# Layer-2 aggregation: PSUM layout of the per-tile message sums, and when the tensor engine issues their matmuls

A Trainium2 kernel in raw Bass, reviewed for correctness before it was run.

## The reference

~~~python
import numpy as np
import jax
import jax.numpy as jnp
def _softmax(x, axis=-1):
    return jax.nn.softmax(x, axis=axis)
def _gelu(x):
    return jax.nn.gelu(x, approximate=True)
def _silu(x):
    return jax.nn.silu(x)
def _sigmoid(x):
    return jax.nn.sigmoid(x)
def _layernorm(x, axis=-1, eps=1e-05):
    m = jnp.mean(x, axis=axis, keepdims=True)
    v = jnp.var(x, axis=axis, keepdims=True)
    return (x - m) / jnp.sqrt(v + eps)
def _scatter_add(tgt, idx, src, axis=0):
    return tgt.at[idx].add(src)
def _segment_sum(src, seg, n):
    return jax.ops.segment_sum(src, seg, n)
kernel_name = 'mk_gnn_ffn_d1_gnn_r64_79c2c3'
def setup_inputs(seed: int=0):
    np.random.seed(seed)
    _w = jnp.asarray
    def _rec_inputs():
        import jax
        import jax.numpy as jnp
        _gk = jax.random.key(seed)
        x = -8.776e-05 + 1 * jax.random.normal(jax.random.fold_in(_gk, 1), (20000, 256), jnp.float32)
        src = jax.random.randint(jax.random.fold_in(_gk, 2), (10000,), 0, 20000, jnp.int32)
        dst = jax.random.randint(jax.random.fold_in(_gk, 3), (10000,), 0, 20000, jnp.int32)
        _o = jnp.argsort(dst, stable=True)
        src = src[_o]
        dst = dst[_o]
        return (x, src, dst)
    x, src, dst = _rec_inputs()
    def _L0_gnn_setup():
        import jax, jax.numpy as jnp
        import numpy as np
        N = 20000
        E = 5000
        IN = 256
        HID = 512
        OUT = 256
        H = 4
        C1 = HID // 2 // H
        NEG_SLOPE = 0.2
        def gat_conv(x, src, dst, W, a_s, a_d, b, heads, ch):
            h = (x @ W).reshape(-1, heads, ch)
            al_s = jnp.einsum('nhc,hc->nh', h, a_s)
            al_d = jnp.einsum('nhc,hc->nh', h, a_d)
            e = jax.nn.leaky_relu(al_s[src] + al_d[dst], NEG_SLOPE)
            m = jax.ops.segment_max(e, dst, num_segments=N)
            ex = jnp.exp(e - m[dst])
            denom = jax.ops.segment_sum(ex, dst, num_segments=N)
            alpha = ex / denom[dst]
            out = jax.ops.segment_sum(alpha[:, :, None] * h[src], dst, num_segments=N)
            return out.reshape(-1, heads * ch) + b
        key = jax.random.key(seed)
        ks = jax.random.split(key, 10)
        s = 0.1
        return {'x': jax.random.normal(ks[0], (N, IN), jnp.float32), 'edge_index': jax.random.randint(ks[1], (2, E), 0, N, dtype=jnp.int64), 'W1': jax.random.normal(ks[2], (IN, H * C1), jnp.float32) * s, 'att_src1': jax.random.normal(ks[3], (H, C1), jnp.float32) * s, 'att_dst1': jax.random.normal(ks[4], (H, C1), jnp.float32) * s, 'b1': jax.random.normal(ks[5], (H * C1,), jnp.float32) * s, 'W2': jax.random.normal(ks[6], (H * C1, OUT), jnp.float32) * s, 'att_src2': jax.random.normal(ks[7], (1, OUT), jnp.float32) * s, 'att_dst2': jax.random.normal(ks[8], (1, OUT), jnp.float32) * s, 'b2': jax.random.normal(ks[9], (OUT,), jnp.float32) * s}
    _L0_gnn_all = _L0_gnn_setup()
    _L0_gnn_in = {k: v for k, v in _L0_gnn_all.items() if k in ('W1', 'att_src1', 'att_dst1', 'b1', 'W2', 'att_src2', 'att_dst2', 'b2')}
    del _L0_gnn_all
    def _L0_ffn_setup():
        import jax, jax.numpy as jnp
        import numpy as np
        BN_EPS = 0.001
        def _bn(h, g, b, m, v):
            return g * (h - m) * jax.lax.rsqrt(v + BN_EPS) + b
        key = jax.random.key(seed)
        ks = jax.random.split(key, 8)
        B, F, Df = (256, 64, 256)
        E, H, D = (8, 256, 256)
        s1 = 1.0 / np.sqrt(Df)
        s2 = 1.0 / np.sqrt(H)
        return {'x': jax.random.normal(ks[0], (B, F, Df), jnp.float32), 'Wr': jax.random.normal(ks[1], (Df, E), jnp.float32) * s1, 'br': jnp.zeros((E,), jnp.float32), 'W1': jax.random.normal(ks[2], (E, Df, H), jnp.float32) * s1, 'b1': jnp.zeros((E, H), jnp.float32), 'g1': jnp.ones((E, H), jnp.float32), 'be1': jnp.zeros((E, H), jnp.float32), 'm1': jnp.zeros((E, H), jnp.float32), 'v1': jnp.ones((E, H), jnp.float32), 'W2': jax.random.normal(ks[3], (E, H, H), jnp.float32) * s2, 'b2': jnp.zeros((E, H), jnp.float32), 'g2': jnp.ones((E, H), jnp.float32), 'be2': jnp.zeros((E, H), jnp.float32), 'm2': jnp.zeros((E, H), jnp.float32), 'v2': jnp.ones((E, H), jnp.float32), 'Wo': jax.random.normal(ks[4], (E, H, D), jnp.float32) * s2, 'bo': jnp.zeros((E, D), jnp.float32)}
    _L0_ffn_all = _L0_ffn_setup()
    _L0_ffn_in = {k: v for k, v in _L0_ffn_all.items() if k in ('Wr', 'br', 'W1', 'b1', 'g1', 'be1', 'm1', 'v1', 'W2', 'b2', 'g2', 'be2', 'm2', 'v2', 'Wo', 'bo')}
    del _L0_ffn_all
    return {'x': x, 'src': src, 'dst': dst, 'L0_gnn_W1': _L0_gnn_in['W1'], 'L0_gnn_att_src1': _L0_gnn_in['att_src1'], 'L0_gnn_att_dst1': _L0_gnn_in['att_dst1'], 'L0_gnn_b1': _L0_gnn_in['b1'], 'L0_gnn_W2': _L0_gnn_in['W2'], 'L0_gnn_att_src2': _L0_gnn_in['att_src2'], 'L0_gnn_att_dst2': _L0_gnn_in['att_dst2'], 'L0_gnn_b2': _L0_gnn_in['b2'], 'L0_ffn_Wr': _L0_ffn_in['Wr'], 'L0_ffn_br': _L0_ffn_in['br'], 'L0_ffn_W1': _L0_ffn_in['W1'], 'L0_ffn_b1': _L0_ffn_in['b1'], 'L0_ffn_g1': _L0_ffn_in['g1'], 'L0_ffn_be1': _L0_ffn_in['be1'], 'L0_ffn_m1': _L0_ffn_in['m1'], 'L0_ffn_v1': _L0_ffn_in['v1'], 'L0_ffn_W2': _L0_ffn_in['W2'], 'L0_ffn_b2': _L0_ffn_in['b2'], 'L0_ffn_g2': _L0_ffn_in['g2'], 'L0_ffn_be2': _L0_ffn_in['be2'], 'L0_ffn_m2': _L0_ffn_in['m2'], 'L0_ffn_v2': _L0_ffn_in['v2'], 'L0_ffn_Wo': _L0_ffn_in['Wo'], 'L0_ffn_bo': _L0_ffn_in['bo']}
def reference(x, src, dst, L0_gnn_W1, L0_gnn_att_src1, L0_gnn_att_dst1, L0_gnn_b1, L0_gnn_W2, L0_gnn_att_src2, L0_gnn_att_dst2, L0_gnn_b2, L0_ffn_Wr, L0_ffn_br, L0_ffn_W1, L0_ffn_b1, L0_ffn_g1, L0_ffn_be1, L0_ffn_m1, L0_ffn_v1, L0_ffn_W2, L0_ffn_b2, L0_ffn_g2, L0_ffn_be2, L0_ffn_m2, L0_ffn_v2, L0_ffn_Wo, L0_ffn_bo):
    import jax
    import jax.numpy as jnp
    def _L0_gnn_ref(x, edge_index, W1, att_src1, att_dst1, b1, W2, att_src2, att_dst2, b2):
        import jax, jax.numpy as jnp
        import numpy as np
        N = 20000
        E = 5000
        IN = 256
        HID = 512
        OUT = 256
        H = 4
        C1 = HID // 2 // H
        NEG_SLOPE = 0.2
        def gat_conv(x, src, dst, W, a_s, a_d, b, heads, ch):
            h = (x @ W).reshape(-1, heads, ch)
            al_s = jnp.einsum('nhc,hc->nh', h, a_s)
            al_d = jnp.einsum('nhc,hc->nh', h, a_d)
            e = jax.nn.leaky_relu(al_s[src] + al_d[dst], NEG_SLOPE)
            m = jax.ops.segment_max(e, dst, num_segments=N)
            ex = jnp.exp(e - m[dst])
            denom = jax.ops.segment_sum(ex, dst, num_segments=N)
            alpha = ex / denom[dst]
            out = jax.ops.segment_sum(alpha[:, :, None] * h[src], dst, num_segments=N)
            return out.reshape(-1, heads * ch) + b
        loop = jnp.arange(N, dtype=edge_index.dtype)
        src = jnp.concatenate([edge_index[0], loop])
        dst = jnp.concatenate([edge_index[1], loop])
        h1 = jax.nn.relu(gat_conv(x, src, dst, W1, att_src1, att_dst1, b1, H, C1))
        return gat_conv(h1, src, dst, W2, att_src2, att_dst2, b2, 1, OUT)
    def _L0_ffn_ref(x, Wr, br, W1, b1, g1, be1, m1, v1, W2, b2, g2, be2, m2, v2, Wo, bo):
        import jax, jax.numpy as jnp
        import numpy as np
        BN_EPS = 0.001
        def _bn(h, g, b, m, v):
            return g * (h - m) * jax.lax.rsqrt(v + BN_EPS) + b
        feat = jnp.mean(x, axis=0)
        w = jax.nn.softmax(feat @ Wr + br, axis=-1)
        h = jnp.einsum('bfd,edh->bfeh', x, W1) + b1
        h = jax.nn.relu(_bn(h, g1, be1, m1, v1))
        h = jnp.einsum('bfeh,ehk->bfek', h, W2) + b2
        h = jax.nn.relu(_bn(h, g2, be2, m2, v2))
        y = jnp.einsum('bfeh,ehd->bfed', h, Wo) + bo
        return jnp.einsum('bfed,fe->bfd', y, w)
    edge_index = jnp.stack([src, dst])
    x = x + _L0_gnn_ref(_layernorm(x, axis=-1), edge_index, L0_gnn_W1, L0_gnn_att_src1, L0_gnn_att_dst1, L0_gnn_b1, L0_gnn_W2, L0_gnn_att_src2, L0_gnn_att_dst2, L0_gnn_b2)
    x = x + _L0_ffn_ref(_layernorm(x, axis=-1)[None], L0_ffn_Wr, L0_ffn_br, L0_ffn_W1, L0_ffn_b1, L0_ffn_g1, L0_ffn_be1, L0_ffn_m1, L0_ffn_v1, L0_ffn_W2, L0_ffn_b2, L0_ffn_g2, L0_ffn_be2, L0_ffn_m2, L0_ffn_v2, L0_ffn_Wo, L0_ffn_bo)[0]
    return x
_drawn_inputs = setup_inputs
def setup_inputs(seed=0):
    import zlib
    import numpy as np
    out = dict(_drawn_inputs(seed))
    spreads = {'L0_ffn_br': (0.0, 0.497),
     'L0_ffn_b1': (0.0, 0.63),
     'L0_ffn_g1': (1.0, 0.6),
     'L0_ffn_be1': (0.0, 0.648),
     'L0_ffn_m1': (0.0, 0.644),
     'L0_ffn_v1': (1.0, 0.6),
     'L0_ffn_b2': (0.0, 0.446),
     'L0_ffn_g2': (1.0, 0.589),
     'L0_ffn_be2': (0.0, 0.471),
     'L0_ffn_m2': (0.0, 0.454),
     'L0_ffn_v2': (1.0, 0.6),
     'L0_ffn_bo': (0.0, 0.328)}
    factors = {}
    for name, (base, spread) in spreads.items():
        noise = np.random.default_rng([zlib.crc32(name.encode()), seed]).standard_normal(out[name].shape)
        drawn = base * np.exp(spread * noise) if base else spread * noise
        out[name] = jnp.asarray(drawn.astype(out[name].dtype))
    for name, factor in factors.items():
        out[name] = (out[name] * factor).astype(out[name].dtype)
    return out
~~~

## The kernel before

This version passed the check below.

Parts that the change does not touch are left out, as marked.

~~~python
import numpy as np
import concourse.bass as bass
from concourse import mybir
from contextlib import ExitStack
F32 = mybir.dt.float32
F32R = mybir.dt.float32r
BF16 = mybir.dt.bfloat16
I32 = mybir.dt.int32
ALU = mybir.AluOpType
ACT = mybir.ActivationFunctionType
AX = mybir.AxisListType
P = 128
LN_EPS = 1e-5
BN_EPS = 1e-3
SLOPE = 0.2
BIG = 3e38
NOWHERE = 1 << 20
TILE = 128
GROUP = 8
SUPER = 4
def ring(eng, count, front, back, slots=2):
    front(0, 0, 0)
# ... lines 23 to 61 left out
def gnn_ffn(nc, x, src, dst, W1, as1, ad1, b1, W2, as2, ad2, b2, Wr, br,
            fW1, fb1, g1, be1, m1, v1, fW2, fb2, g2, be2, m2, v2, Wo, bo, out):
    N, D = x.shape
    E = src.shape[0]
    HEADS, CH = as1.shape
    HID = HEADS * CH
    NE, _, FH = fW1.shape
    KD = D // P
    KH = FH // P
    SROWS = P * SUPER
    NSUPER = -(-N // SROWS)
    TAIL = N - (NSUPER - 1) * SROWS
    NT = NSUPER * SROWS // TILE
    NG = NT // GROUP
    NPAD = NT * TILE
    EROWS = 125
    ECOLS = E // EROWS
# ... lines 79 to 82 left out
    def dram(name, shape, dt=F32):
        return nc.dram_tensor(name, shape, dt, kind="Internal").ap()
# ... lines 85 to 90 left out
    def sem(name, ctx=top):
        return ctx.enter_context(nc.semaphore(name))
    def sb(ctx, name, shape, dt=F32):
        return ctx.enter_context(nc.sbuf_tensor(name, shape, dt))
    def ps(ctx, name, shape, dt=F32):
        return ctx.enter_context(nc.psum_tensor(name, shape, dt))
# ... lines 97 to 127 left out
def phase_edges_and_layer1(v):
    nc, sem, sb, ps = v["nc"], v["sem"], v["sb"], v["ps"]
    N, D, E, HEADS, CH, HID, NE, FH = (v[n] for n in ("N", "D", "E", "HEADS", "CH", "HID", "NE", "FH"))
    KD, KH, NSUPER, TAIL, NT, EROWS, ECOLS, NPAD = (v[n] for n in ("KD", "KH", "NSUPER", "TAIL", "NT", "EROWS", "ECOLS", "NPAD"))
# ... lines 132 to 137 left out
    HCOLS = W1COLS
    with ExitStack() as ctx:
        S = lambda name: sem("a_" + name, ctx)
# ... lines 141 to 159 left out
        KHID = HID // P
# ... lines 161 to 265 left out
        def _(act):
# ... lines 267 to 295 left out
            def evac_h(i, b, k):
                if not (isinstance(i, int) and i < 2):
                    act.wait_ge(h_stored[(b - 2) % 4], 16 * (k if b < 2 else k + 1))
                for j in range(SUPER):
                    act.wait_ge(h_ready, i * SUPER + j + 1)
# ... lines 301 to 303 left out
        def _(dve):
# ... lines 305 to 337 left out
            def moments(i, b, k):
# ... lines 339 to 347 left out
                chain.close()
                nc.vector.tensor_scalar(vare[b % 2][:], mv[b % 2][:, :, 1], LN_EPS, None, ALU.add).then_inc(var_ready, 1)
            def normalise(i, b, k):
                dve.wait_ge(rstd_ready, i + 1)
                wait_count(dve, zTp_ready, i - 1)
                for j in range(SUPER):
                    ins = nc.vector.tensor_scalar(z[b % 2][:, j, :], xin[b][:, j, :], mv[b % 2][:, j, 0:1], rstd[b % 2][:, j:j + 1],
                                                  ALU.subtract, ALU.mult)
                ins.then_inc(z_ready, 1)
            ring(dve, NSUPER, moments, normalise, 4)
        @block.tensor
        def _(pe):
            for c in range(ECOLS):
                pe.wait_ge(before_ready, c + 1)
                nc.tensor.matmul(cnt_p[:, 0:NT], ones_bf[0:EROWS, :], before[:, c % 4, :], start=(c == 0),
                                 stop=(c == ECOLS - 1)).then_inc(before_used, 1)
            pe.wait_ge(falls_ready, 1)
            nc.tensor.matmul(cnt_p[:, NT:NT + 1], ones_bf[0:EROWS, :], falls_any[:], start=True, stop=True,
                             skip_group_check=True).then_inc(counted, 1)
            pe.wait_ge(params_loaded, 16 * (KD + KHID + 2 * HEADS + 2 * (D // P) + 4))
            pe.wait_ge(const_ready, 1)
            for n, (w, inner, outer) in enumerate(((W1x, KD, KHID), (W2x, KHID, D // P))):
                if n:
                    pe.wait_ge(att_ready, n + 1)
                for k in range(inner):
                    for c in range(outer):
                        q = k * outer + c
                        ins = nc.tensor.transpose(set_p[:, q * P:(q + 1) * P], w[:, k, c * P:(c + 1) * P], ident[:])
                ins.then_inc(pe_set, 1)
            pe.wait_ge(att_ready, 3)
            for k in range(KD):
                for c in range(KHID):
                    nc.tensor.matmul(set_p[:, k * 2 * HEADS:(k + 1) * 2 * HEADS], W1T[:, k, c, :], att[:, c, :],
                                     start=(c == 0), stop=(c == KHID - 1))
            for k in range(KHID):
                for c in range(D // P):
                    ins = nc.tensor.matmul(set_p[:, 64 + 2 * k:66 + 2 * k], W2T[:, k, c, :], att2[:, c, :],
                                           start=(c == 0), stop=(c == D // P - 1))
            ins.then_inc(pe_set, 1)
            pe.wait_ge(att_ready, 4)
            def transpose_z(i, b, k):
                pe.wait_ge(z_ready, i + 1)
                wait_count(pe, zT_ready, i - 1)
                for j in range(SUPER):
                    for c in range(KD):
                        ins = nc.tensor.transpose(zTp[b % 2][:, c, j * P:(j + 1) * P], z[b % 2][:, j, c * P:(c + 1) * P], ident[:])
                ins.then_inc(zTp_ready, 1)
            def project(i, b, k):
                pe.wait_ge(zT_ready, i + 1)
                for j in range(SUPER):
                    wait_count(pe, hrow_ready, i * SUPER + j - 1)
                    for c in range(KD):
                        ins = nc.tensor.matmul(hp[j % 2][:, 0:HCOLS], zT[b % 2][:, c, j * P:(j + 1) * P], W1x[:, c, :],
                                               start=(c == 0), stop=(c == KD - 1))
                    ins.then_inc(h_ready, 1)
            ring(pe, NSUPER, transpose_z, project, 4)
def phase_edge_by_edge(v, layer):
    nc, sem, sb = v["nc"], v["sem"], v["sb"]
    E, NT = v["E"], v["NT"]
    H = v["HEADS"] if layer == 1 else 1
    F = v["HID"] if layer == 1 else v["D"]
    COLS = v["W1COLS"] if layer == 1 else v["W2COLS"]
    C = F // H
    table = v["h1_table"] if layer == 1 else v["h2_table"]
    state, edge_list, bad_i = v["softmax_state"], v["edge_list"], v["bad_i"]
    saved = v["saved_rows"]
    with ExitStack() as ctx:
        S = lambda name: sem(f"s{layer}_" + name, ctx)
        T = lambda name, shape, dt=F32: sb(ctx, f"s{layer}_" + name, shape, dt)
# ... lines 417 to 427 left out
        w = T("w", [1, 2, H])
        add = T("add", [1, F])
        edges_loaded, parts_loaded, first_ready, state_stored = (
            S(n) for n in ("edges_loaded", "parts_loaded", "first_ready", "state_stored"))
# ... lines 432 to 464 left out
        def _(dve):
            with dve.If(dve.value_load(bad_i[0:1, 0:1], min_val=0, max_val=1) > 0):
                init = Chain(dve, dve_chain, 1)
                with dve.Fori(0, NT) as t:
                    init.round(t)
                    dve.wait_ge(parts_loaded, 16 * t + 16)
                    init.link(nc.vector.tensor_tensor(first[:, 0], parts[:, 0], parts[:, 1], ALU.add))
                    nc.vector.scalar_tensor_tensor(out=first[:, 0], in0=first[:, 0], scalar=SLOPE, in1=first[:, 0],
                                                   op0=ALU.mult, op1=ALU.max)
                    nc.vector.memset(first[:, 1], 1.0).then_inc(first_ready, 1)
                chain = Chain(dve, dve_edge, 9)
                with dve.Fori(0, E) as e:
                    chain.round(e)
                    heads = lambda t: t[:, 0:F].rearrange("p (h c) -> p h c", h=H)
                    wide = lambda t: t.unsqueeze(2).broadcast_to([1, H, C])
                    dve.wait_ge(rows_loaded, 48 * e + 48)
                    chain.link(nc.vector.tensor_tensor(score[:], src_row[:, F:F + H], row[:, F + H:F + 2 * H], ALU.add))
                    chain.link(nc.vector.scalar_tensor_tensor(out=score[:], in0=score[:], scalar=SLOPE, in1=score[:],
                                                              op0=ALU.mult, op1=ALU.max))
                    chain.link(nc.vector.tensor_tensor(top[:], st[:, 0], score[:], ALU.max))
                    nc.vector.tensor_tensor(df[:, 0], st[:, 0], top[:], ALU.subtract)
                    nc.vector.tensor_tensor(df[:, 1], score[:], top[:], ALU.subtract).then_inc(df_ready, 1)
                    dve.wait_ge(ex_ready, e + 1)
                    chain.link(nc.vector.tensor_tensor(w[:, 0], st[:, 1], ex[:, 0], ALU.mult))
                    chain.link(nc.vector.tensor_tensor(st[:, 1], w[:, 0], ex[:, 1], ALU.add))
                    chain.link(nc.vector.tensor_scalar(st[:, 0], top[:], 1.0, None, ALU.mult))
                    chain.link(nc.vector.reciprocal(inv[:], st[:, 1]))
                    nc.vector.tensor_tensor(w[:, 0], w[:, 0], inv[:], ALU.mult)
                    chain.link(nc.vector.tensor_tensor(w[:, 1], ex[:, 1], inv[:], ALU.mult))
                    nc.vector.tensor_tensor(heads(add), heads(src_row), wide(w[:, 1]), ALU.mult)
                    chain.link(nc.vector.tensor_tensor(heads(row), heads(row), wide(w[:, 0]), ALU.mult))
                    nc.vector.tensor_tensor(row[:, 0:F], row[:, 0:F], add[:], ALU.add).then_inc(row_ready, 1)
                    chain.close()
def phase_aggregate(v, layer):
    nc, sem, sb, ps = v["nc"], v["sem"], v["sb"], v["ps"]
    N, D, NG = (v[n] for n in ("N", "D", "NG"))
    H = v["HEADS"] if layer == 1 else 1
    F = v["HID"] if layer == 1 else D
    COLS = v["W1COLS"] if layer == 1 else v["W2COLS"]
    C = F // H
    table = v["h1_table"] if layer == 1 else v["h2_table"]
    ident, iota_row, windows, place = v["ident"], v["iota_row"], v["windows"], v["place"]
    KF = F // P
    R = GROUP * H
    ROWS = GROUP * TILE
    SLOTS = 3
    OC = v["W2COLS"] if layer == 1 else D
    AD, ROW, MAX, NEW, SUM = 0, 2 * R, 2 * R + 2 * P, 3 * R + 2 * P, 4 * R + 2 * P
    assert SUM + 2 * R <= 512
    with ExitStack() as ctx:
        S = lambda name: sem(f"g{layer}_" + name, ctx)
        T = lambda name, shape, dt=F32: sb(ctx, f"g{layer}_" + name, shape, dt)
        sources = [T(f"sources{b}", [P, GROUP], I32) for b in range(SLOTS)]
        gat = [T(f"gat{b}", [P, GROUP, COLS]) for b in range(SLOTS)]
        own = [T(f"own{b}", [P, GROUP, COLS]) for b in range(SLOTS)]
        sel = [T(f"sel{b}", [P, GROUP, TILE]) for b in range(SLOTS)]
        selT = T("selT", [P, GROUP, P])
        ad = T("ad", [P, GROUP, 2, H])
        sc = T("sc", [P, 2, GROUP, H])
        rep = T("rep", [P, GROUP, H])
        rows_t = T("rows_t", [R, 2, P])
        news = T("news", [R, P + 1])
        pen = T("pen", [R, P + 1])
        run = T("run", [R, P])
        back_t = T("back_t", [R, P])
        mx = T("mx", [P, GROUP, H])
        df = T("df", [P, 2, GROUP, H])
        ex = [T(f"ex{b}", [P, GROUP, 2, H]) for b in range(SLOTS)]
        w = [T(f"w{b}", [P, 2, GROUP, H]) for b in range(SLOTS)]
        res = [T(f"res{b}", [P, GROUP, OC]) for b in range(SLOTS)]
        bad_far = T("bad_far", [P, 1])
        if layer == 2:
            part = [T(f"part{q}", [P, F]) for q in range(2)]
        else:
            agg = [T(f"agg{q}", [P, F]) for q in range(2)]
            aggT = [T(f"aggT{q}", [P, KF, P]) for q in range(2)]
        selp = ps(ctx, f"g{layer}_selp", [P, GROUP, P])
        small = ps(ctx, f"g{layer}_small", [P, 512])
        sump = [ps(ctx, f"g{layer}_sump{q}", [P, 512]) for q in range(2)]
        if layer == 1:
            aggp = [ps(ctx, f"g1_aggp{q}", [P, 512]) for q in range(2)]
            outp = ps(ctx, "g1_outp", [P, 512])
        gathered = [S(f"gathered{b}") for b in range(SLOTS)]
        own_loaded = [S(f"own_loaded{b}") for b in range(SLOTS)]
        res_stored = [S(f"res_stored{b}") for b in range(SLOTS)]
        place_ready, sel_ready, selp_ready, selT_ready, ad_ready = (
            S(n) for n in ("place_ready", "sel_ready", "selp_ready", "selT_ready", "ad_ready"))
        sc_ready, rows_ready, runs_ready, max_ready, df_ready, exp_ready, msg_ready = (
            S(n) for n in ("sc_ready", "rows_ready", "runs_ready", "max_ready", "df_ready", "exp_ready", "msg_ready"))
        wsum_ready, w_ready = S("wsum_ready"), S("w_ready")
        sums_ready, agg_ready, dve_chain, tile_chain = (S(n) for n in ("sums_ready", "agg_ready", "dve_chain", "tile_chain"))
        if layer == 1:
            aggp_ready, aggT_ready, outp_ready, out_taken = (S(n) for n in ("aggp_ready", "aggT_ready", "outp_ready", "out_taken"))
        else:
            xb_ready = S("xb_ready")
        pool_chain, bad_ready = S("pool_chain"), S("bad_ready")
        block = ctx.enter_context(nc.Block())
        def tile_rows(table, g, rows=ROWS):
            return table[bass.ds(g * ROWS, rows), :].rearrange("(j p) d -> p j d", p=P)
        def groups(eng, select, weigh, tile, after=0):
            def body(g, b, k):
                for u in range(GROUP + after):
                    tile(g, b, k, u)
                    if u < GROUP and not (isinstance(g, int) and g + 1 >= NG):
                        weigh(g + 1, (b + 1) % SLOTS, k + (b + 1) // SLOTS, u)
                    if u < GROUP and not (isinstance(g, int) and g + 2 >= NG):
                        select(g + 2, (b + 2) % SLOTS, u)
            for u in range(GROUP):
                select(0, 0, u)
            for u in range(GROUP):
                weigh(0, 0, 0, u)
                select(1, 1, u)
            turns = (NG - 2) // SLOTS
            for g in range(SLOTS):
                body(g, g, 0)
            if turns > 1:
                with eng.Fori(1, turns) as k:
                    for b in range(SLOTS):
                        body(SLOTS * k + b, b, k)
            for g in range(SLOTS * turns, NG):
                body(g, g % SLOTS, g // SLOTS)
        @block.sync
        def _(sp):
            def load(g, b, k):
                wait_count(sp, agg_ready, (g - 2) * GROUP)
                sp.dma_start(own[b][:], tile_rows(table, g)).then_inc(own_loaded[b], 16)
                if layer == 2:
                    if not (isinstance(g, int) and g < SLOTS):
                        sp.wait_ge(res_stored[b], 16 * k)
                    if isinstance(g, int) and g == NG - 1:
# ... lines 595 to 597 left out
                        sp.dma_start(res[b][0:rest, full], v["x"][N - rest:N, :]).then_inc(own_loaded[b], 16)
                    else:
                        sp.dma_start(res[b][:], tile_rows(v["x"], g)).then_inc(own_loaded[b], 16)
            def store(g, b, k):
                if layer == 1:
                    sp.wait_ge(out_taken, (g + 1) * GROUP)
                    sp.dma_start(tile_rows(v["h2_table"], g), res[b][:]).then_inc(res_stored[b], 16)
                else:
                    sp.wait_ge(agg_ready, (g + 1) * GROUP)
                    sp.dma_start(tile_rows(v["x2_table"], g), res[b][:]).then_inc(res_stored[b], 16)
            ring(sp, NG, load, stores_later(store, NG, SLOTS), SLOTS)
            for b in range(SLOTS):
                sp.wait_ge(res_stored[b], 16 * ((NG - b + SLOTS - 1) // SLOTS))
        own_dmas = 1 if layer == 1 else 2
        def own_count(g, k):
            more = 1 if layer == 2 and isinstance(g, int) and g == NG - 1 else 0
            return 16 * own_dmas * k + 16 * (own_dmas + more)
        @block.gpsimd
        def _(pool):
            nc.gpsimd.memset(news[:], 1.0).then_inc(place_ready, 1)
            def gather(g, b, k):
                wait_count(pool, sums_ready, (g - 2) * GROUP)
                nc.gpsimd.tensor_copy(sources[b][:], windows[:, bass.ds(g * GROUP, GROUP), 0]).then_inc(pool_chain, 1)
                hold(pool, pool_chain, g + 1, v["waits_passed"])
                for j in range(GROUP):
                    pool.indirect_dma_start(gat[b][:, j, :], None, table,
                                            bass.IndirectOffsetOnAxis(ap=sources[b][:, j:j + 1], axis=0)).then_inc(gathered[b], 16)
            def residual(g, b, k):
                if layer == 2:
                    pool.wait_ge(own_loaded[b], own_count(g, k))
                    nc.gpsimd.tensor_tensor(res[b][:], res[b][:], v["b2_row"][:].unsqueeze(1).broadcast_to([P, GROUP, D]),
                                            ALU.add).then_inc(xb_ready, 1)
            ring(pool, NG, gather, residual, SLOTS)
        @block.scalar
# ... lines 632 to 660 left out
        def _(dve):
            nc.vector.tensor_scalar(bad_far[:], v["bad"][:], float(NOWHERE), None, ALU.mult).then_inc(bad_ready, 1)
            dve.wait_ge(bad_ready, 1)
            nc.vector.scalar_tensor_tensor(out=place[:], in0=windows[:, :, 1], scalar=bad_far[:, 0:1], in1=v["tile_base"][:],
                                           op0=ALU.add, op1=ALU.subtract).then_inc(place_ready, 1)
            dve.wait_ge(place_ready, 2)
            chain = Chain(dve, dve_chain, 10)
            chain_t = Chain(dve, tile_chain, 2 if layer == 1 else 1)
            heads = lambda t: t.rearrange("p (h c) -> p h c", h=H)
            def select(g, b, u):
                if u == 6:
                    wait_count(dve, sums_ready, (g - 2) * GROUP)
                    for j in range(GROUP):
                        ins = nc.vector.tensor_scalar(sel[b][:, j, :], iota_row[:], place[:, bass.ds(g * GROUP + j, 1)], None,
                                                      ALU.is_equal)
                    ins.then_inc(sel_ready, 1)
            def weigh(g, b, k, u):
                if u == 1:
# ... lines 679 to 681 left out
                    nc.vector.tensor_scalar(rep[:], place[:, bass.ds(g * GROUP, GROUP)].unsqueeze(2).broadcast_to([P, GROUP, H]),
                                            1.0, None, ALU.mult)
                    dve.wait_ge(gathered[b], 16 * GROUP * k + 16 * GROUP)
                    nc.vector.tensor_tensor(sc[:, 0], gat[b][:, :, F:F + H], ad[:, :, 1, :], ALU.add)
                    chain.link(nc.vector.tensor_tensor(sc[:, 1], ad[:, :, 0, :], ad[:, :, 1, :], ALU.add))
                    nc.vector.scalar_tensor_tensor(out=sc[:], in0=sc[:], scalar=SLOPE, in1=sc[:], op0=ALU.mult,
                                                   op1=ALU.max).then_inc(sc_ready, 1)
                if u == 2:
                    dve.wait_ge(rows_ready, g + 1)
                    chain.link(nc.vector.tensor_copy(rows_t[:], small[0:R, ROW:ROW + 2 * P].rearrange("r (s e) -> r s e", s=2)))
                    chain.link(nc.vector.tensor_tensor(news[:, 1:P], rows_t[:, 1, 1:P], rows_t[:, 1, 0:P - 1], ALU.not_equal))
                    chain.link(nc.vector.tensor_scalar(pen[:], news[:, 0:P + 1], -BIG, None, ALU.mult))
                    chain.link(nc.vector.tensor_tensor_scan(run[:], pen[:, 0:P], rows_t[:, 0, :], -BIG, ALU.add, ALU.max))
                    nc.vector.tensor_tensor_scan(back_t[:, ::-1], pen[:, 1:P + 1][:, ::-1], run[:, ::-1], -BIG, ALU.add,
                                                 ALU.max).then_inc(runs_ready, 1)
                if u == 3:
                    dve.wait_ge(max_ready, g + 1)
                    chain.link(nc.vector.tensor_tensor(mx[:], small[:, MAX:MAX + R].rearrange("p (j h) -> p j h", j=GROUP), sc[:, 1], ALU.max))
                    chain.link(nc.vector.tensor_tensor(df[:], sc[:], mx[:].unsqueeze(1).broadcast_to([P, 2, GROUP, H]), ALU.subtract))
                    nc.vector.tensor_scalar(df[:], df[:], 0.0, None, ALU.min).then_inc(df_ready, 1)
                if u == 4:
                    dve.wait_ge(exp_ready, g + 1)
                    nc.vector.scalar_tensor_tensor(
                        out=ex[b][:, :, 1, :], in0=ex[b][:, :, 1, :], scalar=-1.0,
                        in1=small[:, NEW:NEW + R].rearrange("p (j h) -> p j h", j=GROUP), op0=ALU.add, op1=ALU.mult)
                    nc.vector.tensor_tensor(
                        gat[b][:, :, 0:F].rearrange("p j (h c) -> p j h c", h=H), gat[b][:, :, 0:F].rearrange("p j (h c) -> p j h c", h=H),
                        ex[b][:, :, 0, :].unsqueeze(3).broadcast_to([P, GROUP, H, C]), ALU.mult).then_inc(msg_ready, 1)
                if u == 6:
                    sums = small[:, SUM:SUM + 2 * R].rearrange("p (j s h) -> p s j h", j=GROUP, s=2)
                    dve.wait_ge(wsum_ready, g + 1)
                    chain.link(nc.vector.tensor_scalar(w[b][:, 0], sums[:, 1], 1.0, None, ALU.add))
                    chain.link(nc.vector.tensor_tensor(w[b][:, 1], w[b][:, 0], sums[:, 0], ALU.add))
                    nc.vector.reciprocal(w[b][:, 1], w[b][:, 1]).then_inc(w_ready, 1)
                    chain.close()
            def tile(g, b, k, u):
                chain_t.round(g * GROUP + u)
                mine, q = own[b][:, u, 0:F], u % 2
                if u == 0:
                    dve.wait_ge(w_ready, g + 1)
                    if layer == 2:
                        dve.wait_ge(xb_ready, g + 1)
                if layer == 1:
                    wait_count(dve, aggp_ready, g * GROUP + u - 1)
                    chain_t.link(nc.vector.tensor_tensor(heads(agg[q][:]), heads(mine),
                                                         w[b][:, 0, u, :].unsqueeze(2).broadcast_to([P, H, C]), ALU.mult))
                dve.wait_ge(sums_ready, g * GROUP + u + 1)
                if layer == 1:
                    chain_t.link(nc.vector.tensor_tensor(agg[q][:], sump[q][:, 0:F], agg[q][:], ALU.add))
                    nc.vector.tensor_tensor(heads(agg[q][:]), heads(agg[q][:]), w[b][:, 1, u, :].unsqueeze(2).broadcast_to([P, H, C]),
                                            ALU.mult).then_inc(agg_ready, 1)
                else:
                    chain_t.link(nc.vector.scalar_tensor_tensor(out=part[q][:], in0=mine, scalar=w[b][:, 0, u, 0:1],
                                                                in1=sump[q][:, 0:F], op0=ALU.mult, op1=ALU.add))
                    nc.vector.scalar_tensor_tensor(out=res[b][:, u, :], in0=part[q][:], scalar=w[b][:, 1, u, 0:1],
                                                   in1=res[b][:, u, :], op0=ALU.mult, op1=ALU.add).then_inc(agg_ready, 1)
                chain_t.close()
            groups(dve, select, weigh, tile)
        @block.tensor
        def _(pe):
            def select(g, b, u):
                if u == 7:
                    pe.wait_ge(sel_ready, g + 1)
                    wait_count(pe, selT_ready, g)
                    for j in range(GROUP):
                        ins = nc.tensor.transpose(selp[:, j, :], sel[b][:, j, :], ident[:])
                    ins.then_inc(selp_ready, 1)
            def weigh(g, b, k, u):
                if u == 0:
                    pe.wait_ge(selT_ready, g + 1)
                    pe.wait_ge(own_loaded[b], own_count(g, k))
                    wait_count(pe, w_ready, g)
                    for j in range(GROUP):
                        ins = nc.tensor.matmul(small[:, AD + j * 2 * H:AD + (j + 1) * 2 * H], selT[:, j, :], own[b][:, j, F:F + 2 * H],
                                               start=True, stop=True)
                    ins.then_inc(ad_ready, 1)
                if u == 2:
                    pe.wait_ge(sc_ready, g + 1)
                    nc.tensor.transpose(small[0:R, ROW:ROW + P], sc[:, 0].rearrange("p j h -> p (j h)"), ident[:])
                    nc.tensor.transpose(small[0:R, ROW + P:ROW + 2 * P], rep[:].rearrange("p j h -> p (j h)"), ident[:]).then_inc(rows_ready, 1)
                if u == 3:
                    hold(pe, runs_ready, g + 1, v["waits_passed"])
                    nc.tensor.transpose(small[:, MAX:MAX + R], back_t[:], ident[0:R, 0:R])
                    nc.tensor.transpose(small[:, NEW:NEW + R], news[:, 0:P], ident[0:R, 0:R]).then_inc(max_ready, 1)
                if u == 5:
                    pe.wait_ge(msg_ready, g + 1)
                    for j in range(GROUP):
                        ins = nc.tensor.matmul(small[:, SUM + j * 2 * H:SUM + (j + 1) * 2 * H], sel[b][:, j, :],
                                               ex[b][:, j].rearrange("p s h -> p (s h)"), start=True, stop=True)
                    ins.then_inc(wsum_ready, 1)
            def tile(g, b, k, u):
                n = g * GROUP + u
                if u < GROUP:
                    wait_count(pe, agg_ready, n - 1)
                    nc.tensor.matmul(sump[u % 2][:, 0:F], sel[b][:, u, :], gat[b][:, u, 0:F], start=True, stop=True).then_inc(sums_ready, 1)
                if layer == 2:
                    return
                if 1 <= u <= GROUP:
                    q = (u - 1) % 2
                    pe.wait_ge(agg_ready, n)
                    wait_count(pe, aggT_ready, n - 2)
                    for c in range(KF):
                        ins = nc.tensor.transpose(aggp[q][:, c * P:(c + 1) * P], agg[q][:, c * P:(c + 1) * P], ident[:])
                    ins.then_inc(aggp_ready, 1)
                if u >= 2:
                    q = u % 2
                    pe.wait_ge(aggT_ready, n - 1)
                    wait_count(pe, out_taken, n - 2)
                    for c in range(KF):
                        ins = nc.tensor.matmul(outp[:, 0:OC], aggT[q][:, c, :], v["W2x"][:, c, :],
                                               start=(c == 0), stop=(c == KF - 1))
                    ins.then_inc(outp_ready, 1)
            groups(pe, select, weigh, tile, 0 if layer == 2 else 2)
def phase_experts(v):
    nc, sem, sb, ps = v["nc"], v["sem"], v["sb"], v["ps"]
    D, NE, FH, KD, KH, NSUPER, TAIL = (v[n] for n in ("D", "NE", "FH", "KD", "KH", "NSUPER", "TAIL"))
    ident, wh, wl, scale, shift = v["ident"], v["wh"], v["wl"], v["scale"], v["shift"]
    last = NSUPER - 1
    with ExitStack() as ctx:
        S = lambda name: sem("e_" + name, ctx)
        T = lambda name, shape, dt=F32: sb(ctx, "e_" + name, shape, dt)
        xin = [T(f"xin{b}", [P, SUPER, D]) for b in range(2)]
        z = T("z", [P, SUPER, D])
        z_hi = [T(f"z_hi{b}", [P, KD, SUPER * P], F32R) for b in range(2)]
        z_lo = [T(f"z_lo{b}", [P, KD, SUPER * P], F32R) for b in range(2)]
        stats = T("stats", [P, SUPER, 6])
        mv = T("mv", [P, SUPER, 2])
        vare = T("vare", [P, SUPER])
        rstd = T("rstd", [P, SUPER])
        logit = T("logit", [P, SUPER, NE])
        top1 = T("top1", [P, SUPER])
        tot = T("tot", [P, SUPER])
        share = [T(f"share{b}", [P, SUPER, NE]) for b in range(2)]
        shareT = T("shareT", [NE, SUPER * P])
        acc = [T(f"acc{b}", [P, SUPER, D]) for b in range(2)]
        h = [T(f"h{l}", [P, KH, SUPER * P]) for l in (1, 2)]
        h_hi = [T(f"h{l}_hi", [P, KH, SUPER * P], F32R) for l in (1, 2)]
        h_lo = [T(f"h{l}_lo", [P, KH, SUPER * P], F32R) for l in (1, 2)]
        up = [ps(ctx, f"e_u{l}", [P, KH, 512]) for l in (1, 2)]
        yp = ps(ctx, "e_y", [P, SUPER, D])
        misc = ps(ctx, "e_misc", [P, 2, 512])
        x_loaded = [S(f"x_loaded{b}") for b in range(2)]
        out_stored = [S(f"out_stored{b}") for b in range(2)]
# ... lines 825 to 831 left out
        y_ready, y_taken, tot_ready = S("y_ready"), S("y_taken"), S("tot_ready")
        width = lambda i: 1 if isinstance(i, int) and i == last else SUPER
        HALVES = 2
        halves = lambda i: 1 if isinstance(i, int) and i == last else HALVES
        def half_count(i, e, q):
            if isinstance(i, int) and i == last:
# ... lines 838 to 858 left out
        def _(sp):
            def load(i, b, k):
                wait_count(sp, acc_ready, i - 1)
                if isinstance(i, int) and i == last:
                    sp.dma_start(xin[b][:, 0:1, :], row_view(v["x2_table"], i, P, 1)).then_inc(x_loaded[b], 16)
                else:
                    sp.dma_start(xin[b][:], row_view(v["x2_table"], i)).then_inc(x_loaded[b], 16)
            def store(i, b, k):
                sp.wait_ge(y_taken, half_count(i, NE - 1, halves(i) - 1))
                if isinstance(i, int) and i == last:
                    sp.dma_start(row_view(v["out"], i, TAIL, 1), acc[b][0:TAIL, 0:1, :]).then_inc(out_stored[b], 16)
                else:
                    sp.dma_start(row_view(v["out"], i), acc[b][:]).then_inc(out_stored[b], 16)
            ring(sp, NSUPER, load, stores_later(store, NSUPER))
# ... lines 873 to 875 left out
        def _(pool):
            def power(i, b, k):
                pool.wait_ge(var_ready, i + 1)
                nc.gpsimd.tensor_tensor(rstd[:], vare[:], v["eps_half"][:, 0:SUPER], ALU.pow).then_inc(rstd_ready, 1)
            ring(pool, NSUPER, power, lambda i, b, k: None)
        @block.scalar
        def _(act):
# ... lines 883 to 908 left out
        def _(dve):
            chain = Chain(dve, dve_chain, 5)
            def ahead(i, b, k, n):
                w = width(i)
                if n == 0:
# ... lines 914 to 921 left out
                    chain.link(ins)
                    nc.vector.tensor_scalar(vare[:], mv[:, :, 1], LN_EPS, None, ALU.add).then_inc(var_ready, 1)
                if n == 1:
                    dve.wait_ge(rstd_ready, i + 1)
                    for j in range(w):
                        ins = nc.vector.tensor_scalar(z[:, j, :], xin[b][:, j, :], mv[:, j, 0:1], rstd[:, j:j + 1],
                                                      ALU.subtract, ALU.mult)
                    ins.then_inc(z_ready, 1)
                if n == 3:
# ... lines 931 to 935 left out
                if n == 4:
                    dve.wait_ge(logit_ready, i + 1)
                    lg = misc[:, 0, 0:w * NE].rearrange("p (j e) -> p j e", j=w)
                    chain.link(nc.vector.tensor_tensor(logit[:, 0:w], lg, v["br_row"][:].unsqueeze(1).broadcast_to([P, w, NE]), ALU.add))
                    chain.link(nc.vector.tensor_reduce(top1[:, 0:w], logit[:, 0:w], axis=AX.X, op=ALU.max))
                    nc.vector.tensor_tensor(logit[:, 0:w], logit[:, 0:w], top1[:, 0:w].unsqueeze(2).broadcast_to([P, w, NE]),
                                            ALU.subtract).then_inc(exp_in, 1)
                if n == 5:
                    dve.wait_ge(exp_ready, i + 1)
                    chain.link(nc.vector.tensor_reduce(tot[:, 0:w], share[b][:, 0:w], axis=AX.X, op=ALU.add))
                    nc.vector.reciprocal(tot[:, 0:w], tot[:, 0:w]).then_inc(tot_ready, 1)
                    dve.wait_ge(tot_ready, i + 1)
                    nc.vector.tensor_tensor(share[b][:, 0:w], share[b][:, 0:w], tot[:, 0:w].unsqueeze(2).broadcast_to([P, w, NE]),
                                            ALU.mult).then_inc(share_ready, 1)
                    chain.close()
                if n == 6:
                    dve.wait_ge(shareT_p, i + 1)
                    nc.vector.tensor_copy(shareT[:, 0:w * P], misc[0:NE, 1, 0:w * P]).then_inc(shareT_ready, 1)
                if n == 7:
# ... lines 955 to 957 left out
                    both = misc[:].rearrange("p q (j d) -> p (q j) d", d=D)
                    nc.vector.tensor_tensor(acc[b][:, 0:w], both[:, 0:w], xin[b][:, 0:w], ALU.add).then_inc(acc_ready, 1)
            def low(l, i, e, w):
                for c in range(KH):
# ... lines 962 to 964 left out
            def step(i, b, k, e):
# ... lines 966 to 975 left out
                for q in range(halves(i)):
# ... lines 977 to 979 left out
                    for j in range(q * 2, min(q * 2 + 2, w)):
                        ins = nc.vector.scalar_tensor_tensor(out=acc[b][:, j, :], in0=yp[:, j, :], scalar=share[b][:, j, e:e + 1],
                                                             in1=acc[b][:, j, :], op0=ALU.mult, op1=ALU.add)
                    ins.then_inc(y_taken, 1)
            experts(dve, ahead, step)
# ... lines 985 to 1050 left out
_INS = ["x", "src", "dst", "L0_gnn_W1", "L0_gnn_att_src1", "L0_gnn_att_dst1", "L0_gnn_b1", "L0_gnn_W2", "L0_gnn_att_src2",
# ... lines 1052 to 1054 left out
def kernel(**inputs):
# ... lines 1056 to 1061 left out
    for name in _INS:
        a = _np.ascontiguousarray(inputs[name])
        arrays[f"in_{name}"] = a
        args.append(nc.dram_tensor(f"in_{name}", a.shape, _mybir.dt.from_np(a.dtype), kind="ExternalInput").ap())
    shape = inputs["x"].shape
    args.append(nc.dram_tensor("out_0", shape, _mybir.dt.float32, kind="ExternalOutput").ap())
# ... lines 1068 to 1071 left out
~~~

## The change

In the second graph layer there is no second projection, so the PSUM banks that layer 1 gives to `aggp` and `outp` are free. The change gives layer 2 one sum slot per tile of a group, `sump` as `[P, GROUP, F]`, instead of two alternating buffers. The tensor engine can then issue all eight selection matmuls of a group together at `u == 0`, and each matmul waits only for its own slot's previous reader. Layer 1 keeps its two buffers and its issue order, reached through the shared `sum_of` helper.

~~~diff
--- before.py
+++ after.py
@@ -539,12 +539,17 @@
             agg = [T(f"agg{q}", [P, F]) for q in range(2)]
             aggT = [T(f"aggT{q}", [P, KF, P]) for q in range(2)]
         selp = ps(ctx, f"g{layer}_selp", [P, GROUP, P])
         small = ps(ctx, f"g{layer}_small", [P, 512])
-        sump = [ps(ctx, f"g{layer}_sump{q}", [P, 512]) for q in range(2)]
+        SUMS = 2 if layer == 1 else GROUP
         if layer == 1:
+            sump = [ps(ctx, f"g1_sump{q}", [P, 512]) for q in range(SUMS)]
             aggp = [ps(ctx, f"g1_aggp{q}", [P, 512]) for q in range(2)]
             outp = ps(ctx, "g1_outp", [P, 512])
+            sum_of = lambda u: sump[u % SUMS][:, 0:F]
+        else:
+            sump = ps(ctx, "g2_sump", [P, SUMS, F])
+            sum_of = lambda u: sump[:, u, :]
         gathered = [S(f"gathered{b}") for b in range(SLOTS)]
         own_loaded = [S(f"own_loaded{b}") for b in range(SLOTS)]
         res_stored = [S(f"res_stored{b}") for b in range(SLOTS)]
         place_ready, sel_ready, selp_ready, selT_ready, ad_ready = (
@@ -726,14 +731,14 @@
                     chain_t.link(nc.vector.tensor_tensor(heads(agg[q][:]), heads(mine),
                                                          w[b][:, 0, u, :].unsqueeze(2).broadcast_to([P, H, C]), ALU.mult))
                 dve.wait_ge(sums_ready, g * GROUP + u + 1)
                 if layer == 1:
-                    chain_t.link(nc.vector.tensor_tensor(agg[q][:], sump[q][:, 0:F], agg[q][:], ALU.add))
+                    chain_t.link(nc.vector.tensor_tensor(agg[q][:], sum_of(u), agg[q][:], ALU.add))
                     nc.vector.tensor_tensor(heads(agg[q][:]), heads(agg[q][:]), w[b][:, 1, u, :].unsqueeze(2).broadcast_to([P, H, C]),
                                             ALU.mult).then_inc(agg_ready, 1)
                 else:
                     chain_t.link(nc.vector.scalar_tensor_tensor(out=part[q][:], in0=mine, scalar=w[b][:, 0, u, 0:1],
-                                                                in1=sump[q][:, 0:F], op0=ALU.mult, op1=ALU.add))
+                                                                in1=sum_of(u), op0=ALU.mult, op1=ALU.add))
                     nc.vector.scalar_tensor_tensor(out=res[b][:, u, :], in0=part[q][:], scalar=w[b][:, 1, u, 0:1],
                                                    in1=res[b][:, u, :], op0=ALU.mult, op1=ALU.add).then_inc(agg_ready, 1)
                 chain_t.close()
             groups(dve, select, weigh, tile)
@@ -770,11 +775,12 @@
                                                ex[b][:, j].rearrange("p s h -> p (s h)"), start=True, stop=True)
                     ins.then_inc(wsum_ready, 1)
             def tile(g, b, k, u):
                 n = g * GROUP + u
-                if u < GROUP:
-                    wait_count(pe, agg_ready, n - 1)
-                    nc.tensor.matmul(sump[u % 2][:, 0:F], sel[b][:, u, :], gat[b][:, u, 0:F], start=True, stop=True).then_inc(sums_ready, 1)
+                for t in ((u,) if layer == 1 else range(GROUP) if u == 0 else ()):
+                    if t < GROUP:
+                        wait_count(pe, agg_ready, g * GROUP + t - SUMS + 1)
+                        nc.tensor.matmul(sum_of(t), sel[b][:, t, :], gat[b][:, t, 0:F], start=True, stop=True).then_inc(sums_ready, 1)
                 if layer == 2:
                     return
                 if 1 <= u <= GROUP:
                     q = (u - 1) % 2
~~~

## The check

The check is the build for the chip, then a run in the instruction-level simulator with its race detector on. The run must end, and the outputs must be finite and agree with the reference within bounds. The ways it can end:

A. it passes
B. a data race: two accesses to the same memory (SBUF, PSUM or DRAM) that nothing orders, a PSUM bank conflict among them
C. a semaphore race: a wait that different increments can meet, or an increment or clear that is not ordered with a wait and can change what the wait sees
D. deadlock or hang: instructions wait on each other for ever, whether the build finds the cycle, the simulator stops, or the run times out
E. NaN or inf turns up in an output or on the way
F. wrong values: finite, but they differ from the reference by more than the check allows
G. a read of memory that was never written or still holds another tile's data, or an access out of bounds
H. the build refuses the kernel: no space, an operand or instruction that the hardware rules do not allow, or a check of the builder such as low-precision accumulation
I. the chip stops the program with an error

## The review, before the run

**Layer 1.** `SUMS = 2`, so the wait `g * GROUP + t - SUMS + 1` equals the old `n - 1`. The tuple `(u,)` with `if t < GROUP` keeps the old guard, and `sum_of(u)` is the same bank and columns. Layer 1 is unchanged.

**PSUM space in layer 2.** `selp` is 8·128·4 = 4 KiB, or 2 banks. `small` takes 1 bank. `sump` is 8·256·4 = 8 KiB, or 4 banks. That makes 7 of 8, and each 1 KiB matmul output lies inside one bank.

**Written bits.** Slots 2m and 2m+1 share a bank, so the `start=True` of the odd slot clears the even slot's bits. Every group is a single matmul with `stop=True`, and clearing bits leaves data alone. `small` already packs eight such matmuls. Safe.

**Reuse of one slot.** Matmul (g, t) waits for `agg_ready >= 8g + t - 7`, which is the completion of DVE tile (g-1, t). The read of `sump` precedes that increment. At the address level this is ordered.

**SBUF operands.**
- `gat[b]` is scaled before `msg_ready`, and PE waits for that in `weigh` at u = 5, ahead of the batch.
- Pool's gather and DVE's `select` reuse slots on `sums_ready >= 8(g-2)`, counted on matmul completion. Earlier sums do not weaken this.
- `own` and `res` follow `agg_ready` as before.

**Deadlock.** The strictest new wait is t = 7, `agg_ready >= 8g`, meaning DVE tile (g-1, 7). That tile needs `sums_ready >= 8g`, already posted by the previous batch. DVE's earlier steps, `wsum_ready` for group g and the `sel` work for g+1, are fed by PE instructions before this batch. No cycle.

**Semaphores.** `sums_ready` is raised only by PE and `agg_ready` only by DVE, eight per group, 160 in all over NG = 20. Matmul order stays t = 0..7, so `sums_ready >= 8g + u + 1` still names the right tile.

**Bank sharing between PE and DVE: least trust.** Before, each `sump[q]` was a whole `[P, 512]` bank. PE wrote one while DVE read the other, and `agg_ready >= n - 1` kept PE out of a bank being read.

Now slots 0 and 1 are the two halves of one bank, as are 2/3, 4/5 and 6/7. PE issues the batch without waiting, between the slots of a pair, for DVE's read of the even slot in that group.

- With g = 0 every wait count is zero or negative. Matmul 0 raises `sums_ready` to 1, and matmul 1 starts at once.
- DVE tile 0 passes `dve.wait_ge(sums_ready, 1)` and runs `scalar_tensor_tensor(... in1=sum_of(u) ...)`, reading columns 0:256 of the bank whose columns 256:512 matmul 1 is writing.
- With g = 1, t = 1 PE needs `agg_ready >= 2`, which is tile (0, 1). DVE tile (1, 0) needs `sums_ready >= 9`. Neither orders the matmul into slot 1 against the read of slot 0.
- Across groups, matmul (g, 6) needs tile (g-1, 6) only, while DVE may still be reading slot 7 of the same bank for tile (g-1, 7).

The overlap is likely in time as well. Before the batch PE waits for `sel_ready` and runs eight transposes. DVE after `sel_ready` has only tile (g-1, 7) left, so it should be waiting at `sums_ready` when matmul 0 finishes.

The PSUM page of the Trainium skill says that two engines in one bank and 32-partition quadrant at once collide, even at disjoint columns. All 128 partitions are used here, so every quadrant is shared.

Elsewhere the kernel respects banks. `small` is fully handed back and forth. The experts' `yp`, also two 256-column tiles per bank, is consumed by DVE in halves of two tiles, which is one bank each. Nothing like that guards the new `sump`.

**Numerics.** The products and order within each tile are unchanged.

Chances: A 0.15, B 0.77, C 0.01, D 0.02, E 0.01, F 0.01, G 0.01, H 0.01, I 0.01.

Forecast: B

## The result

The version failed with a data race.

~~~text
PsumBankConflict: PSUM bank conflict (core 0): DVE READ(g2_sump) and the earlier PE WRITE(g2_sump) both use PSUM bank 3, partitions 0-31, and nothing orders them: the earlier instruction is PE instruction #2135 and engine DVE is only synchronized with PE instructions through #2134. Two engines may not access one 2048-byte PSUM bank within the same 32-partition quadrant at the same time, reads included and whether or not their bytes overlap (here partitions 0-127 on PE and 0-127 on DVE): the bank is one single-ported RAM per partition and the hardware does not arbitrate. On trn2 the NEFF runs to completion and NRT reports TRAINIUM_NC_ERROR_TYPE_PSUM_COLLISION (NRT_EXEC_COMPLETED_WITH_ERR, code 1004), a colliding read can return corrupted data and a colliding Activation or DVE write is mostly dropped; measured for every pairing of a PE write, an Activation read or write and a DVE read or write in one block, clean across quadrants and across banks. Order the two with a semaphore wait, or put them on different banks. (neuron-cc's scheduler fences such pairs, in a pass concourse does not run; Tile serializes the accesses to each PSUM bank.)
Prior Instruction I-7447 :  PE Matmult out=[dt.float32@g2_sump_set+256:[[2048, 128], [1, 256]]] in=[dt.float32@g2_gat0_set+258:[[2064, 128], [1, 256]], dt.float32@g2_sel0_set+128:[[1024, 128], [1, 128]]] start_tensor_calc=True stop_tensor_calc=True tile_size=(128, 128) tile_position=(0, 0)  update:S[g2_sums_ready]++1
Current Instruction I-6560 : DVE TensorScalarPtr wait:S[g2_sums_ready]>=1 out=[dt.float32@g2_part0_set:[[256, 128], [1, 256]]] in=[dt.float32@g2_own0_set:[[2064, 128], [1, 256]], dt.float32@g2_w0_set:[[16, 128], [1, 1]], dt.float32@g2_sump_set:[[2048, 128], [1, 256]]] op0=AluOpType.mult reverse0=False op1=AluOpType.add reverse1=False apply_transpose=False is_tensor_scalar_addr=False is_scalar_tensor_tensor=True is_tensor_tensor_scan=False negate_second_output=False  update:S[g2_tile_chain]++1
~~~

## The repair

A later version passed the same check. Against the failing version:

~~~diff
--- before.py
+++ after.py
@@ -724,19 +724,19 @@
                 mine, q = own[b][:, u, 0:F], u % 2
                 if u == 0:
                     dve.wait_ge(w_ready, g + 1)
                     if layer == 2:
                         dve.wait_ge(xb_ready, g + 1)
                 if layer == 1:
                     wait_count(dve, aggp_ready, g * GROUP + u - 1)
                     chain_t.link(nc.vector.tensor_tensor(heads(agg[q][:]), heads(mine),
                                                          w[b][:, 0, u, :].unsqueeze(2).broadcast_to([P, H, C]), ALU.mult))
-                dve.wait_ge(sums_ready, g * GROUP + u + 1)
+                dve.wait_ge(sums_ready, g * GROUP + (u if layer == 1 else u | 1) + 1)
                 if layer == 1:
                     chain_t.link(nc.vector.tensor_tensor(agg[q][:], sum_of(u), agg[q][:], ALU.add))
                     nc.vector.tensor_tensor(heads(agg[q][:]), heads(agg[q][:]), w[b][:, 1, u, :].unsqueeze(2).broadcast_to([P, H, C]),
                                             ALU.mult).then_inc(agg_ready, 1)
                 else:
                     chain_t.link(nc.vector.scalar_tensor_tensor(out=part[q][:], in0=mine, scalar=w[b][:, 0, u, 0:1],
                                                                 in1=sum_of(u), op0=ALU.mult, op1=ALU.add))
                     nc.vector.scalar_tensor_tensor(out=res[b][:, u, :], in0=part[q][:], scalar=w[b][:, 1, u, 0:1],
                                                    in1=res[b][:, u, :], op0=ALU.mult, op1=ALU.add).then_inc(agg_ready, 1)
@@ -772,19 +772,19 @@
                     pe.wait_ge(msg_ready, g + 1)
                     for j in range(GROUP):
                         ins = nc.tensor.matmul(small[:, SUM + j * 2 * H:SUM + (j + 1) * 2 * H], sel[b][:, j, :],
                                                ex[b][:, j].rearrange("p s h -> p (s h)"), start=True, stop=True)
                     ins.then_inc(wsum_ready, 1)
             def tile(g, b, k, u):
                 n = g * GROUP + u
                 for t in ((u,) if layer == 1 else range(GROUP) if u == 0 else ()):
                     if t < GROUP:
-                        wait_count(pe, agg_ready, g * GROUP + t - SUMS + 1)
+                        wait_count(pe, agg_ready, g * GROUP + t - 1 if layer == 1 else (g - 1) * GROUP + (t | 1) + 1)
                         nc.tensor.matmul(sum_of(t), sel[b][:, t, :], gat[b][:, t, 0:F], start=True, stop=True).then_inc(sums_ready, 1)
                 if layer == 2:
                     return
                 if 1 <= u <= GROUP:
                     q = (u - 1) % 2
                     pe.wait_ge(agg_ready, n)
                     wait_count(pe, aggT_ready, n - 2)
                     for c in range(KF):
                         ins = nc.tensor.transpose(aggp[q][:, c * P:(c + 1) * P], agg[q][:, c * P:(c + 1) * P], ident[:])
~~~

## Which parts matter

Each of these was run through the same check:

- only the part of the repair at lines 733 to 733 (from `dve.wait_ge(sums_ready, g * GROUP + u + 1)`) of the failing version: failed with a data race ("PsumBankConflict: PSUM bank conflict (core 0): PE WRITE(g2_sump) and the earlier DVE READ(g2_sump) both use PSUM bank 6, partitions 0-31, and nothing orders them: the earlier instruction is DVE instruction #1699 and engine PE is only synchronized with DVE instructions through #1698. Two engines may not access one 2048-byte PSUM bank within the same 32-partition quadrant at the same time, reads included and whether or not their bytes overlap (here partitions 0-127 on DVE and 0-127 on PE): the bank is one single-ported RAM per partition and the hardware do")
- only the part of the repair at lines 781 to 781 (from `wait_count(pe, agg_ready, g * GROUP + t - SUMS + 1)`) of the failing version: failed with a data race, as before

## Why

**The fault.** Layer 2 used to have two buffers `g2_sump{q}`, each `[P, 512]` and so a whole 2 KiB bank. PE filled one while DVE read the other. The new line `sump = ps(ctx, "g2_sump", [P, SUMS, F])` gives each slot 256 fp32 columns, or 1 KiB, so slots 2m and 2m+1 share a bank. The waits are still counted per slot, and an even slot's waits do not cover its odd neighbour in the same bank.

**The message.** The DVE instruction waits on `S[g2_sums_ready]>=1`. Since the wait is `g * GROUP + u + 1`, this is g = 0, u = 0. It reads `g2_sump_set` at offset 0, which is slot 0.

The PE instruction writes `g2_sump_set+256`, which is slot 1. Its inputs are `g2_gat0_set+258` (one row of 258 columns on) and `g2_sel0_set+128`, so t = 1.

In g = 0 the PE wait value is t - 7, which for t = 1 is -6, so PE does not wait for DVE between the two matmuls. Matmul 0 raises `sums_ready` to 1 and DVE may start. DVE is then synchronized through PE #2134, and matmul 1 is #2135. The columns are disjoint, but the bank and quadrants are the same.

**The repair.** It changes two waits, and both are needed.
- DVE now waits for `g * GROUP + (u | 1) + 1`. An even tile waits until the matmul of its odd neighbour has finished, so no PE write is left in the bank when the first of the pair is read.
- PE now waits for `(g - 1) * GROUP + (t | 1) + 1`. An even matmul waits until the odd tile of the previous group has been read.

Odd u and t keep their old values. The layer 1 arm `g * GROUP + t - 1` equals the old expression with `SUMS = 2`, so it restates the wait and repairs nothing.

**What the part runs decide.** With only the PE line, the check failed as before, because the first conflict lies inside one group. With only the DVE line, the conflict turns round: a PE write meets an earlier DVE read in bank 6.

Slots 0 and 1 are in bank 3, so bank 6 holds slots 6 and 7. Under the old PE wait, slot 7 of the next group waits for tile 7 of this one. Slot 6 waits only for tile 6. So the open pair is the write of slot 6 against the previous group's read of slot 7.

The code order agrees. On DVE, `select` at u = 6 posts `sel_ready`, and tile 7 follows. PE waits for that `sel_ready` at u = 7, before the next group's batch. PE is thereby synchronized with all that precedes tile 7. This fits the adjacent numbers #1698 and #1699, and explains why banks 3 to 5 were not named first.

**Cure.** With both lines, both writes to a bank precede both reads, and both reads precede the next group's writes. That removes the overlap itself. No cycle arises: the strictest PE wait is still 8g, as before the repair, and the changed DVE wait is met by matmuls that PE issues without needing that group's tiles.

**Not settled.** The message of the DVE-only run is cut before its instructions, so its loop trip is not shown. Nothing shows how much the accesses would overlap in time. Giving each slot its own bank is not an option here, since eight such banks plus `selp` and `small` exceed eight (arithmetic, not run).

## On a chip

Yes, whenever the two accesses meet in time. The Trainium skill's PSUM page says that hardware does not arbitrate between two engines in one bank and quadrant, that the run ends with a collision error, and that colliding reads mostly return wrong data, disjoint columns included. Whether these two would overlap in a given run is not shown.

## The review in hindsight

The forecast was right, and the pair named first is the pair in the tool's message: DVE's read of slot 0 against matmul 1 in g = 0.

The deciding step was leaving the address level. The review first closed slot reuse with "At the address level this is ordered", then asked the question again per bank, noting that slots 0 and 1 are the two halves of one bank. Putting g = 0 into the wait count showed that PE does not pause between the pair.

It also found the second direction: "matmul (g, 6) needs tile (g-1, 6) only, while DVE may still be reading slot 7". The run with only the DVE line repaired failed in bank 6, where only that pair is left open.

The argument that the overlap is "likely in time" was not needed. The message objects that nothing orders the two, whatever their timing.

## What to carry to other kernels

When PSUM buffers are made smaller so that more of them fit, work out which of them now share a 2 KiB bank, and recheck the waits per bank and quadrant instead of per buffer. Check both directions: each read must be ordered with every write of the batch into its bank, and the next batch's first write into a bank must wait for the last read of that bank. Here each direction needed its own wait, and repairing either one alone still failed.
